# A change to a kernel

A Trainium2 kernel in Tile for eight cores. Each change is traced through the code before it is run; then its result is given, and at the end why.

## The inputs

From the reference program:

~~~python
kernel_name = 'mk_decoder_postln_d1_seqx_r4_a57417'
~~~

The reference program's inputs, by name, type and shape, before any split over the cores:

~~~text
x: bfloat16 [16, 256, 256]
ctx_1024: bfloat16 [16, 77, 256]
L0_attn_w_qkv: bfloat16 [768, 256]
L0_attn_w_out: bfloat16 [256, 256]
L0_attn_b_out: bfloat16 [256]
L0_xattn_Wq: bfloat16 [256, 256]
L0_xattn_bq: bfloat16 [256]
L0_xattn_Wk: bfloat16 [256, 256]
L0_xattn_bk: bfloat16 [256]
L0_xattn_Wv: bfloat16 [256, 256]
L0_xattn_bv: bfloat16 [256]
L0_ffn_ln1_weight: bfloat16 [256]
L0_ffn_ln1_bias: bfloat16 [256]
L0_ffn_ln2_weight: bfloat16 [256]
L0_ffn_ln2_bias: bfloat16 [256]
L0_ffn_qkv_weight: bfloat16 [384, 256]
L0_ffn_proj_weight: bfloat16 [256, 256]
L0_ffn_router_weight: bfloat16 [8, 256]
L0_ffn_moe_w1: bfloat16 [8, 256, 512]
L0_ffn_moe_w2: bfloat16 [8, 512, 256]
~~~

## The kernel

This version passes the check below.

~~~python
import numpy as np
import ml_dtypes
from concourse import mybir, bass
BF = mybir.dt.bfloat16
F32 = mybir.dt.float32
U32 = mybir.dt.uint32
AF = mybir.ActivationFunctionType
ALU = mybir.AluOpType
AX = mybir.AxisListType
EPS = 1e-5
ALL = [list(range(8))]
def input_shard_spec():
    b = ("core_a", "core_b", "hbm")
    return {"x": (b, None, None), "ctx_1024": (b, None, None)}
def _constants():
    p = np.arange(128)
    ident = np.eye(128)
    hmask = (p[:, None] // 16 == p[None, :] // 16).astype(np.float64)
    jt = np.arange(64) // 16
    kmask = np.where(p[:, None] < 64, 0.25, 1.0) * (p[:, None] // 16 % 4 == jt[None, :])
    seq = np.array([2 * (o % 8) + o // 8 for o in range(16)])
    neg = np.zeros((128, 128))
    neg[:16, :] = np.where(seq[:, None] > seq[p % 16][None, :], -1e30, 0.0)
    hot = np.zeros((128, 512))
    hot[:16, :] = np.arange(16)[:, None] == (np.arange(512)[None, :] % 16)
    cb = np.concatenate([hmask, kmask, neg, hot], 1).astype(ml_dtypes.bfloat16)
    eps = np.tile(np.array([[EPS, EPS * EPS, 1e-6, -1.0]]), (128, 1))
    iota = np.tile(np.arange(8)[None, :], (128, 1))
    cf = np.concatenate([eps, iota], 1).astype(np.float32)
    return ident.astype(ml_dtypes.bfloat16), cb, cf
def kernel(tc, ins, outs):
    nc = tc.nc
    out = outs[0]
    V, A, T, P, SP = nc.vector, nc.scalar, nc.tensor, nc.gpsimd, nc.sync
    id_np, cb_np, cf_np = _constants()
    id_d = nc.inline_tensor(id_np, name="id_tab")
    cb_d = nc.inline_tensor(cb_np, name="cb_tab")
    cf_d = nc.inline_tensor(cf_np, name="cf_tab")
    with (
        tc.sbuf_pool(name="sb", bufs=1) as sb,
        tc.sbuf_pool(name="wk", bufs=2) as wk,
        tc.psum_pool(name="ps", bufs=1) as pp,
    ):
        def psA(name, shape, dt=F32):
            return pp.tile(shape, dt, tag="A", bufs=3, name=name)
        def psH(name, shape, dt=F32):
            return pp.tile(shape, dt, tag="H", bufs=3, name=name)
        def psY(name, shape, dt=F32):
            return pp.tile(shape, dt, tag="Y", bufs=2, name=name)
        turn = [0]
        def psB(name, shape, dt=F32):
            turn[0] += 1
            return (psY if turn[0] % 5 in (2, 4) else psH)(name, shape, dt)
        t_in = sb.tile
        ident_t = t_in([128, 128], BF, name="ident")
        x_sb = t_in([128, 2, 2, 256], BF, name="x_sb")
        wkv = t_in([128, 4, 256], BF, name="wkv")
        wqq = t_in([128, 2, 256], BF, name="wqq")
        cb = t_in([128, 832], BF, name="cb")
        cf = t_in([128, 12], F32, name="cf")
        ctx = t_in([77, 2, 256], BF, name="ctx")
        wq = t_in([128, 2, 256], BF, name="wq")
        wkk = t_in([128, 2, 256], BF, name="wkk")
        wv = t_in([128, 2, 256], BF, name="wv")
        wo = t_in([128, 2, 256], BF, name="wo")
        vec = t_in([10, 128], BF, name="vec")
        brow = t_in([1, 2, 256], BF, name="brow")
        wf = t_in([128, 3, 256], BF, name="wf")
        wp = t_in([128, 2, 256], BF, name="wp")
        wr = t_in([8, 256], BF, name="wr")
        w1 = t_in([128, 8, 2, 512], BF, name="w1")
        w2 = t_in([128, 8, 4, 256], BF, name="w2")
        def rows(k):
            return ins[k].rearrange("(t p) c -> p t c", p=128)
        A.dma_start(out=ident_t[:], in_=id_d[:, :])
        SP.dma_start(out=x_sb[:, 0], in_=ins["x"][:, 0:128, :].rearrange("s p c -> p s c"))
        A.dma_start(out=wkv[:], in_=rows("L0_attn_w_qkv")[:, 2:6])
        SP.dma_start(out=x_sb[:, 1], in_=ins["x"][:, 128:256, :].rearrange("s p c -> p s c"))
        A.dma_start(out=wqq[:], in_=rows("L0_attn_w_qkv")[:, 0:2])
        SP.dma_start(out=cf[:], in_=cf_d[:, :])
        SP.dma_start(out=cb[:], in_=cb_d[:, :])
        SP.dma_start(out=wo[:], in_=rows("L0_attn_w_out"))
        SP.dma_start(out=wkk[:], in_=rows("L0_xattn_Wk"))
        SP.dma_start(out=wq[:], in_=rows("L0_xattn_Wq"))
        SP.dma_start(out=ctx[:], in_=ins["ctx_1024"].rearrange("s k c -> k s c"))
        P.dma_start(out=brow[:, 0, :], in_=ins["L0_attn_b_out"].rearrange("(o c) -> o c", o=1))
        for i, k in enumerate(["L0_xattn_bq", "L0_ffn_ln1_weight", "L0_ffn_ln1_bias", "L0_ffn_ln2_weight", "L0_ffn_ln2_bias"]):
            P.dma_start(out=vec[2 * i:2 * i + 2, :], in_=ins[k].rearrange("(t p) -> t p", p=128))
        P.dma_start(out=brow[:, 1, :], in_=ins["L0_xattn_bv"].rearrange("(o c) -> o c", o=1))
        SP.dma_start(out=wv[:], in_=rows("L0_xattn_Wv"))
        SP.dma_start(out=wf[:], in_=rows("L0_ffn_qkv_weight"))
        SP.dma_start(out=wp[:], in_=rows("L0_ffn_proj_weight"))
        SP.dma_start(out=wr[:], in_=ins["L0_ffn_router_weight"][:, :])
        for e in range(0, 8, 2):
            SP.dma_start(out=w1[:, e:e + 2], in_=ins["L0_ffn_moe_w1"][e:e + 2].rearrange("e (t p) f -> p e t f", p=128))
            SP.dma_start(out=w2[:, e:e + 2], in_=ins["L0_ffn_moe_w2"][e:e + 2].rearrange("e (t p) c -> p e t c", p=128))
        ident = ident_t[:]
        hmask = cb[:, 0:128]
        kmask = cb[:, 128:192]
        negm = cb[0:16, 192:320]
        hot = cb[0:16, 320:832]
        eps1 = cf[:, 0:1]
        eps2 = cf[:, 1:2]
        eps6 = cf[:, 2:3]
        neg1 = cf[:, 3:4]
        iota8 = cf[:, 4:12]
        A.preload_act_table_set("natural_log_exp_and_others")
        wz = t_in([128, 256], BF, name="wz")
        V.memset(wz[:], 0.5)
        onest = t_in([128, 512], BF, name="onest")
        V.memset(onest[:], 1.0)
        ones = onest[0:1, 0:128]
        mhalf = t_in([128, 8], F32, name="mhalf")
        P.memset(mhalf[:], -0.5)
        ebase = t_in([128, 8], F32, name="ebase")
        P.memset(ebase[:], float(np.e))
        identf_t = t_in([128, 128], F32, name="identf")
        P.tensor_copy(identf_t[:], ident)
        identf = identf_t[:]
        pw = psA("pw", [128, 256])
        for i in range(14):
            T.matmul(pw[:], wz[:, 0:128], wz[:], start=True, stop=True)
        nr = [t_in([128, 2, 256], BF, name=f"nr{h}") for h in range(2)]
        xr = [t_in([128, 2, 256], F32, name=f"xr{h}") for h in range(2)]
        every = [[t_in([128, 8, 256], BF, name=f"every{h}{s}") for s in range(2)] for h in range(2)]
        ev = [0]
        def evac(o, i):
            ev[0] ^= 1
            if ev[0]:
                V.tensor_copy(o, i)
            else:
                A.copy(o, i)
        with tc.collective(
            replica_groups=ALL,
            shared_outs=[t[:] for t in (*nr, *xr, *every[0], *every[1])],
            sems=9,
        ) as cc:
            xT = t_in([128, 2, 512], BF, name="xT")
            for h in range(2):
                pt = psA("pt", [128, 2, 256], BF)
                for s in range(2):
                    for kt in range(2):
                        T.transpose(pt[:, kt, s * 128:(s + 1) * 128], x_sb[:, h, s, kt * 128:(kt + 1) * 128], ident)
                evac(xT[:, :, h * 256:(h + 1) * 256], pt[:])
            wkvT = t_in([128, 2, 512], BF, name="wkvT")
            for kt in range(2):
                pt = psB("ptw", [128, 512], BF)
                for o in range(4):
                    T.transpose(pt[:, o * 128:(o + 1) * 128], wkv[:, o, kt * 128:(kt + 1) * 128], ident)
                evac(wkvT[:, kt, :], pt[:])
            wqT = t_in([128, 2, 256], BF, name="wqT")
            pt = psB("ptw", [128, 2, 256], BF)
            for kt in range(2):
                for o in range(2):
                    T.transpose(pt[:, kt, o * 128:(o + 1) * 128], wqq[:, o, kt * 128:(kt + 1) * 128], ident)
            evac(wqT[:], pt[:])
            def elu1(dst, src):
                e = wk.tile([128, 512], BF, name="elu_e", tag="elu_e")
                A.activation(e[:], src, AF.Exp, bias=neg1)
                V.scalar_tensor_tensor(dst, e[:], 1.0, src, ALU.min, ALU.max)
            k_sb = [t_in([128, 2, 256], BF, name=f"k_sb{h}") for h in range(2)]
            v_sb = [t_in([128, 2, 256], BF, name=f"v_sb{h}") for h in range(2)]
            qT = t_in([128, 2, 512], BF, name="qT")
            for h in range(2):
                pk = psB("pk", [128, 512])
                T.matmul(pk[:], ones, onest[0:1, :], start=True, stop=False, skip_group_check=True)
                for s in range(2):
                    t = (2 * h + s) * 128
                    for kt in range(2):
                        T.matmul(pk[:, s * 256:(s + 1) * 256], xT[:, kt, t:t + 128], wkvT[:, kt, 0:256], start=False, stop=kt == 1, skip_group_check=True)
                elu1(k_sb[h][:].rearrange("p s c -> p (s c)"), pk[:])
            for h in range(2):
                pvv = psA("pvv", [128, 2, 256])
                for s in range(2):
                    t = (2 * h + s) * 128
                    for kt in range(2):
                        T.matmul(pvv[:, s, :], xT[:, kt, t:t + 128], wkvT[:, kt, 256:512], start=kt == 0, stop=kt == 1)
                evac(v_sb[h][:], pvv[:])
            for h in range(2):
                pq = psB("pq", [128, 2, 256])
                T.matmul(pq[:].rearrange("p a t -> p (a t)"), ones, onest[0:1, :], start=True, stop=False, skip_group_check=True)
                for hh in range(2):
                    for kt in range(2):
                        T.matmul(pq[:, hh, :], wqT[:, kt, hh * 128:(hh + 1) * 128], xT[:, kt, h * 256:(h + 1) * 256], start=False, stop=kt == 1, skip_group_check=True)
                elu1(qT[:, h], pq[:].rearrange("p a t -> p (a t)"))
            pks = psA("pks", [128, 4, 128])
            pkv = psA("pkv", [128, 4, 128])
            for dst, rhs in ((pks, None), (pkv, v_sb)):
                for s in range(2):
                    for hh in range(2):
                        c = slice(hh * 128, (hh + 1) * 128)
                        for h in range(2):
                            r = onest[:, 0:128] if rhs is None else rhs[h][:, s, c]
                            T.matmul(dst[:, 2 * s + hh, :], k_sb[h][:, s, c], r, start=h == 0, stop=h == 1)
            ksm = t_in([128, 4, 128], BF, name="ksm")
            kvm = t_in([128, 4, 128], BF, name="kvm")
            V.tensor_tensor(ksm[:], pks[:], hmask.unsqueeze(1).to_broadcast([128, 4, 128]), ALU.mult)
            V.tensor_tensor(kvm[:], pkv[:], hmask.unsqueeze(1).to_broadcast([128, 4, 128]), ALU.mult)
            oT = t_in([128, 2, 2, 256], BF, name="oT")
            def linear(h, ps):
                pd = ps("pd", [128, 2, 2, 128])
                pn = ps("pn", [128, 2, 2, 128])
                for i, (dst, m) in enumerate(((pd, ksm), (pn, kvm))):
                    for hh in range(2):
                        for s in range(2):
                            t = (2 * hh + s) * 128
                            T.matmul(dst[:, hh, s, :], m[:, 2 * s + hh, :], qT[:, h, t:t + 128], start=True, stop=True)
                    if i == 0:
                        yield
                yield
                z = wk.tile([128, 512], F32, name="z", tag="z")
                A.activation(z[:], pd[:].rearrange("p a s t -> p (a s t)"), AF.Ln, bias=eps6)
                A.activation(z[:], z[:], AF.Exp, scale=-1.0)
                yield
                V.tensor_tensor(oT[:, h].rearrange("p a t -> p (a t)"), pn[:].rearrange("p a s t -> p (a s t)"), z[:], ALU.mult)
            woT = t_in([128, 2, 256], BF, name="woT")
            wvT = t_in([128, 2, 256], BF, name="wvT")
            def transposed(src, dst):
                pt = psY("ptw", [128, 2, 256], BF)
                for kt in range(2):
                    for o in range(2):
                        T.transpose(pt[:, kt, o * 128:(o + 1) * 128], src[:, o, kt * 128:(kt + 1) * 128], ident)
                A.copy(dst[:], pt[:])
            ctxT = t_in([128, 2, 154], BF, name="ctxT")
            vT = t_in([128, 10], F32, name="vT")
            vTb = t_in([128, 10], BF, name="vTb")
            mth = t_in([128, 2, 256], BF, name="mth")
            mtl = t_in([128, 2, 256], BF, name="mtl")
            vvh = t_in([128, 2], BF, name="vvh")
            vvl = t_in([128, 2], BF, name="vvl")
            gh = t_in([128, 2, 154], BF, name="gh")
            gl = t_in([128, 2, 154], BF, name="gl")
            vrh = t_in([1, 154], BF, name="vrh")
            vrl = t_in([1, 154], BF, name="vrl")
            def key_prep():
                transposed(wo, woT)
                pt = psH("ptw", [128, 2, 2, 78], BF)
                for kt in range(2):
                    for s in range(2):
                        T.transpose(pt[:, kt, s, 0:77], ctx[:, s, kt * 128:(kt + 1) * 128], ident[0:77, 0:77])
                V.tensor_copy(ctxT[:].rearrange("p a (s k) -> p a s k", s=2), pt[:, :, :, 0:77])
                pt = psH("ptw", [128, 10], BF)
                T.transpose(pt[:], vec[:, :], ident[0:10, 0:10])
                V.tensor_copy(vTb[:], pt[:])
                V.tensor_copy(vT[:], pt[:])
                yield
                pm = psH("pm", [128, 2, 256])
                for ct in range(2):
                    for d in range(2):
                        T.matmul(pm[:, ct, :], wkk[:, d, ct * 128:(ct + 1) * 128], wq[:, d, :], start=d == 0, stop=d == 1)
                yield
                A.copy(mth[:], pm[:])
                yield
                V.tensor_tensor(mtl[:], pm[:], mth[:], ALU.subtract)
                yield
                puv = psH("puv", [128, 2])
                for ct in range(2):
                    for d in range(2):
                        T.matmul(puv[:, ct:ct + 1], wkk[:, d, ct * 128:(ct + 1) * 128], vTb[:, d:d + 1], start=d == 0, stop=d == 1)
                pg = psH("pg", [128, 2, 154])
                for ct in range(2):
                    n = 0
                    for w in (mth, mtl):
                        for c2 in range(2):
                            T.matmul(pg[:, ct, :], w[:, c2, ct * 128:(ct + 1) * 128], ctxT[:, c2, :], start=n == 0, stop=n == 3)
                            n += 1
                yield
                A.copy(gh[:], pg[:])
                yield
                V.tensor_copy(vvh[:], puv[:])
                V.tensor_tensor(vvl[:], puv[:], vvh[:], ALU.subtract)
                V.tensor_tensor(gl[:], pg[:], gh[:], ALU.subtract)
                yield
                pr = psH("pr", [1, 154])
                n = 0
                for w in (vvh, vvl):
                    for c2 in range(2):
                        T.matmul(pr[:], w[:, c2:c2 + 1], ctxT[:, c2, :], start=n == 0, stop=n == 3)
                        n += 1
                yield
                A.copy(vrh[:], pr[:])
                V.tensor_tensor(vrl[:], pr[:], vrh[:], ALU.subtract)
            def moments(srcs, nm):
                n = len(srcs)
                st = wk.tile([128, n, 6], F32, name="st" + nm, tag="st", bufs=4)
                mv = wk.tile([128, n, 2], F32, name="mv" + nm, tag="mv", bufs=6)
                for i, src in enumerate(srcs):
                    V.bn_stats(st[:, i, :], src)
                    V.bn_aggr(mv[:, i, :], st[:, i, :])
                return mv
            def neg_mr(mv, r, nm):
                nb = wk.tile([128, 2, 1], F32, name="nb" + nm, tag="nb", bufs=4)
                V.scalar_tensor_tensor(nb[:], mv[:, :, 0:1], -1.0, r, ALU.mult, ALU.mult)
                return nb
            x2f = t_in([128, 2, 2, 256], F32, name="x2f")
            ns = [t_in([128, 2, 256], BF, name=f"ns{h}") for h in range(2)]
            xs = [t_in([128, 2, 256], F32, name=f"xs{h}") for h in range(2)]
            vh = t_in([77, 2, 256], BF, name="vh")
            vl = t_in([77, 2, 256], BF, name="vl")
            def value_prep():
                transposed(wv, wvT)
                yield
                pv = psY("pv", [77, 2, 256])
                for s in range(2):
                    for c2 in range(2):
                        T.matmul(pv[:, s, :], ctxT[:, c2, s * 77:(s + 1) * 77], wvT[:, c2, :], start=c2 == 0, stop=False)
                    T.matmul(pv[:, s, :], onest[0:1, 0:77], brow[:, 1, :], start=False, stop=True)
                A.copy(vh[:], pv[:])
                yield
                V.tensor_tensor(vl[:], pv[:], vh[:], ALU.subtract)
            def send(h):
                cc.remote_dma_broadcast_einops(nr[h][:], ns[h][:], remote_sem=cc.sems[2 * h], rearrange="R (b S) t c -> S (R b) t c")
                cc.remote_dma_broadcast_einops(xr[h][:], xs[h][:], remote_sem=cc.sems[2 * h + 1], rearrange="R (b S) t c -> S (R b) t c")
                cc.wait_inc(cc.sems[2 * h], 16, acquire=[nr[h][:]])
                cc.wait_inc(cc.sems[2 * h + 1], 16, acquire=[xr[h][:]])
            def stage2(h, ps):
                py = [ps("py", [128, 256]) for s in range(2)]
                for s in range(2):
                    T.matmul(py[s][:], ident, x_sb[:, h, s, :], start=True, stop=False)
                    T.matmul(py[s][:], ones, brow[:, 0, :], start=False, stop=False)
                    for hh in range(2):
                        T.matmul(py[s][:], oT[:, h, hh, s * 128:(s + 1) * 128], woT[:, hh, :], start=False, stop=hh == 1)
                yield
                mv = moments([py[0][:], py[1][:]], "1")
                yield
                r = wk.tile([128, 2, 1], F32, name="r1", tag="r1")
                A.activation(r[:], mv[:, :, 1:2], AF.Ln, bias=eps1)
                A.activation(r[:], r[:], AF.Exp, scale=-0.5)
                yield
                nb = neg_mr(mv, r[:], "1")
                yield
                V.tensor_scalar(x2f[:, h, 0, :], py[0][:], mv[:, 0, 0:1], r[:, 0], ALU.subtract, ALU.mult)
                A.activation(x2f[:, h, 1, :], py[1][:], AF.Identity, bias=nb[:, 1], scale=r[:, 1])
                yield
                px = ps("px", [128, 2, 2, 128])
                for s in range(2):
                    for kt in range(2):
                        T.transpose(px[:, s, kt, :], x2f[:, h, s, kt * 128:(kt + 1) * 128], identf)
                yield
                xh = wk.tile([128, 2, 2, 128], BF, name="xh", tag="xh")
                xl = wk.tile([128, 2, 2, 128], BF, name="xl", tag="xl")
                A.copy(xh[:], px[:])
                yield
                V.tensor_tensor(xl[:], px[:], xh[:], ALU.subtract)
                yield
                pc = ps("pc", [128, 2, 80])
                for s in range(2):
                    k = slice(s * 77, (s + 1) * 77)
                    T.matmul(pc[:, s, 0:77], ones, vrh[:, k], start=True, stop=False)
                    T.matmul(pc[:, s, 0:77], ones, vrl[:, k], start=False, stop=False)
                    for a, g in ((xh, gh), (xh, gl), (xl, gh)):
                        for kt in range(2):
                            T.matmul(pc[:, s, 0:77], a[:, s, kt, :], g[:, kt, k], start=False, stop=a is xl and kt == 1)
                yield
                nmx = wk.tile([128, 2], F32, name="nmx", tag="nmx")
                V.tensor_reduce(nmx[:], pc[:, :, 0:77], AX.X, ALU.max, negate=True)
                yield
                pe = wk.tile([128, 2, 77], BF, name="pe", tag="pe")
                sm = wk.tile([128, 2], F32, name="sm", tag="sm")
                for s in range(2):
                    A.activation(pe[:, s, :], pc[:, s, 0:77], AF.Exp, bias=nmx[:, s:s + 1], accum_out=sm[:, s:s + 1])
                yield
                rs = wk.tile([128, 2], F32, name="rsm", tag="rsm")
                V.reciprocal(rs[:], sm[:])
                yield
                ppt = ps("ppt", [77, 2, 128], BF)
                for s in range(2):
                    T.transpose(ppt[:, s, :], pe[:, s, :], ident)
                yield
                pT = wk.tile([77, 2, 128], BF, name="pT", tag="pT")
                V.tensor_copy(pT[:], ppt[:])
                yield
                po = ps("po", [128, 2, 256])
                for s in range(2):
                    T.matmul(po[:, s, :], pT[:, s, :], vh[:, s, :], start=True, stop=False)
                    T.matmul(po[:, s, :], pT[:, s, :], vl[:, s, :], start=False, stop=True)
                yield
                y2 = wk.tile([128, 2, 256], F32, name="y2", tag="y2")
                for s in range(2):
                    V.scalar_tensor_tensor(y2[:, s, :], po[:, s, :], rs[:, s:s + 1], x2f[:, h, s, :], ALU.mult, ALU.add)
                yield
                mv = moments([y2[:, 0, :], y2[:, 1, :]], "2")
                yield
                r = wk.tile([128, 4, 1], F32, name="r2", tag="r2")
                A.activation(r[:, 0:2], mv[:, :, 1:2], AF.Ln, bias=eps1)
                A.activation(r[:, 2:4], mv[:, :, 1:2], AF.Ln, bias=eps2, scale=1.0 + EPS)
                A.activation(r[:], r[:], AF.Exp, scale=-0.5)
                yield
                for s in range(2):
                    V.tensor_scalar(ns[h][:, s, :], y2[:, s, :], mv[:, s, 0:1], r[:, 2 + s], ALU.subtract, ALU.mult)
                for s in range(2):
                    P.tensor_scalar(xs[h][:, s, :], y2[:, s, :], mv[:, s, 0:1], r[:, s], ALU.subtract, ALU.mult)
                yield
                send(h)
            wqf = t_in([128, 2, 256], BF, name="wqf")
            wkvp = t_in([128, 2, 576], BF, name="wkvp")
            wpp = t_in([128, 2, 256], BF, name="wpp")
            wpT = t_in([64, 4, 256], BF, name="wpT")
            wrT = t_in([128, 2, 8], F32, name="wrT")
            def third_prep():
                for kt in range(2):
                    pt = psY("ptw", [128, 384], BF)
                    for o in range(3):
                        T.transpose(pt[:, o * 128:(o + 1) * 128], wf[:, o, kt * 128:(kt + 1) * 128], ident)
                    for ih in range(2):
                        A.mul(
                            wqf[:, kt, ih * 128:(ih + 1) * 128].rearrange("p (i j d) -> p i j d", i=2, j=4),
                            pt[:, 0:256].rearrange("p (j ih i d) -> p ih i j d", j=4, ih=2, i=2)[:, ih],
                            0.25,
                        )
                    diag = wkvp[:, kt, :].rearrange("p (j x) -> p j x", x=144)[:, :, 0:128].rearrange("p j (a y) -> p j a y", a=2)[:, :, :, 0:16]
                    A.copy(diag, pt[:, 256:384].rearrange("p (a j d) -> p j a d", a=2, j=4))
                    yield
                pt = psY("ptw", [64, 4, 256], BF)
                for i in range(4):
                    for o in range(2):
                        T.transpose(pt[:, i, o * 128:(o + 1) * 128], wpp[:, o, i * 64:(i + 1) * 64], ident)
                A.copy(wpT[:], pt[:])
                yield
                pt = psY("ptw", [128, 2, 8], BF)
                for kt in range(2):
                    T.transpose(pt[:, kt, :], wr[:, kt * 128:(kt + 1) * 128], ident[0:8, 0:8])
                V.tensor_copy(wrT[:], pt[:])
            P.memset(wkvp[:], 0.0)
            for o in range(2):
                P.tensor_copy(wpp[:, o, :].rearrange("p (i j d) -> p j i d", i=4, j=4), wp[:, o, :].rearrange("p (j i d) -> p j i d", j=4, i=4))
            l2T = [t_in([128, 2, 256], BF, name=f"l2T{h}") for h in range(2)]
            acc = [t_in([128, 2, 256], F32, name=f"acc{h}") for h in range(2)]
            gw = [t_in([128, 2, 8], F32, name=f"gw{h}") for h in range(2)]
            def pow_rstd(mv, nm):
                n = mv.shape[1]
                ve = wk.tile([128, n, 1], F32, name="ve" + nm, tag="ve" + nm)
                r = wk.tile([128, n, 1], F32, name="r" + nm, tag="r" + nm)
                V.tensor_scalar(ve[:], mv[:, :, 1:2], EPS, None, ALU.add)
                P.tensor_tensor(r[:], ve[:], mhalf[:, 0:n].unsqueeze(2), ALU.pow)
                return r
            def act_rstd(mv, nm):
                r = wk.tile([128, 1, 1], F32, name="ra" + nm, tag="ra" + nm)
                A.activation(r[:], mv[:, :, 1:2], AF.Ln, bias=eps1)
                A.activation(r[:], r[:], AF.Exp, scale=-0.5)
                return r
            def attn(h):
                p1 = psH if h else psA
                tT = wk.tile([128, 2, 256], BF, name="tT", tag="tT")
                pts = []
                for kt in range(2):
                    pt = p1("pnt", [128, 256], BF)
                    for sl in range(2):
                        T.transpose(pt[:, sl * 128:(sl + 1) * 128], nr[h][:, sl, kt * 128:(kt + 1) * 128], ident)
                    pts.append(pt)
                yield
                for kt in range(2):
                    o = tT[:, kt, :].rearrange("p (b l r) -> p l r b", b=16, l=2)
                    i = pts[kt][:].rearrange("p (l r b) -> p l r b", l=2, r=8)
                    w, b = vT[:, 2 + kt:3 + kt], vT[:, 4 + kt:5 + kt]
                    if kt or h:
                        A.activation(o, i, AF.Identity, bias=b, scale=w)
                    else:
                        V.tensor_scalar(o, i, w, b, ALU.mult, ALU.add)
                yield
                pk = [p1("pk3", [128, 2, 256]) for u in range(2)]
                pq = [psY("pq3", [128, 2, 128]) for u in range(2)]
                for u in range(2):
                    for ih in range(2):
                        for kt in range(2):
                            T.matmul(pq[u][:, ih, :], wqf[:, kt, ih * 128:(ih + 1) * 128], tT[:, kt, u * 128:(u + 1) * 128], start=kt == 0, stop=kt == 1)
                for j in range(4):
                    for kt in range(2):
                        T.matmul(pk[j // 2][:, j % 2, :], wkvp[:, kt, j * 128:(j + 1) * 128], tT[:, kt, :], start=kt == 0, stop=kt == 1)
                yield
                q3 = wk.tile([64, 16, 2, 2, 16], BF, name="q3", tag="q3")
                for u in range(2):
                    for il in range(2):
                        o = q3[:, 8 * u:8 * u + 8, :, il, :].rearrange("p b a s -> p a b s")
                        i = pq[u][64 * il:64 * il + 64].rearrange("p a (b s) -> p a b s", b=8)
                        A.copy(o, i)
                yield
                kv = wk.tile([128, 16, 4, 16], BF, name="kv", tag="kv")
                for u in range(2):
                    o = kv[:, :, 2 * u:2 * u + 2, :].rearrange("p b j t -> p j b t")
                    i = pk[u][:].rearrange("p j (b t) -> p j b t", b=16)
                    if u or h:
                        A.copy(o, i)
                    else:
                        V.tensor_copy(o, i)
                yield
                pS = p1("pS", [128, 512])
                T.matmul(pS[:], negm, hot, start=True, stop=False, skip_group_check=True)
                for b in range(16):
                    lhs = q3[:, b].rearrange("p a l s -> p (a l s)")
                    pb = 64 * (b // 2 % 2)
                    cg = 64 * (b // 4 * 2 + b % 2)
                    T.matmul(pS[pb:pb + 64, cg:cg + 64], lhs, kv[0:64, b].rearrange("p j t -> p (j t)"), start=False, stop=True, skip_group_check=True)
                yield
                pV = psY("pV", [128, 8, 64], BF)
                for g in range(8):
                    T.transpose(pV[:, g, :], kv[64:128, 2 * g:2 * g + 2].rearrange("p b j t -> p (b j t)"), ident[64:128, 64:128])
                vb = wk.tile([128, 8, 64], BF, name="vb", tag="vb")
                A.copy(vb[:], pV[:])
                yield
                S3 = pS[:].rearrange("p (g t) -> p g t", t=16)
                mx = wk.tile([128, 32], F32, name="mx", tag="mx")
                V.tensor_reduce(mx[:], S3, AX.X, ALU.max)
                yield
                sd = wk.tile([128, 512], F32, name="sd", tag="sd")
                V.tensor_tensor(sd[:].rearrange("p (g t) -> p g t", t=16), S3, mx[:].unsqueeze(2).to_broadcast([128, 32, 16]), ALU.subtract)
                yield
                se = wk.tile([128, 512], BF, name="se", tag="se")
                se3 = se[:].rearrange("p (g t) -> p g t", t=16)
                A.activation(se[:], sd[:], AF.Exp)
                yield
                ssum = wk.tile([128, 32], F32, name="ssum", tag="ssum")
                V.tensor_reduce(ssum[:], se3, AX.X, ALU.add)
                V.reciprocal(ssum[:], ssum[:])
                yield
                pb3 = wk.tile([128, 512], BF, name="pb3", tag="pb3")
                V.tensor_tensor(pb3[:].rearrange("p (g t) -> p g t", t=16), se3, ssum[:].unsqueeze(2).to_broadcast([128, 32, 16]), ALU.mult)
                yield
                pT3 = wk.tile([128, 512], BF, name="pT3", tag="pT3")
                for u in range(2):
                    pP = psA("pP", [128, 256], BF)
                    for g in range(2):
                        c = (2 * u + g) * 128
                        T.transpose(pP[:, g * 128:(g + 1) * 128], pb3[:, c:c + 128], ident)
                    if u:
                        A.copy(pT3[:, 256:512], pP[:])
                    else:
                        V.tensor_copy(pT3[:, 0:256], pP[:])
                yield
                aT = wk.tile([64, 4, 16, 16], BF, name="aT", tag="aT")
                for r in range(2):
                    pO = psA("pO", [64, 8, 64])
                    rr = slice(64 * r, 64 * r + 64)
                    for g in range(8):
                        T.matmul(pO[:, g, :], vb[rr, g, :], pT3[rr, g * 64:(g + 1) * 64], start=True, stop=True)
                    src = pO[:].rearrange("p g (i s) -> p i s g", i=4)
                    dst = aT[:].rearrange("p i s (g r) -> p r i s g", r=2)[:, r]
                    if r:
                        A.copy(dst, src)
                    else:
                        V.tensor_copy(dst, src)
                yield
                mvs, rr2, n2s, l2fs, pls, hids = [], [], [], [], [], []
                pfs = [psA("pf", [128, 256]) for sl in range(2)]
                for sl in range(2):
                    for i in range(4):
                        lhs = aT[:, i, sl * 8:(sl + 1) * 8, :].rearrange("p s b -> p (s b)")
                        T.matmul(pfs[sl][:], lhs, wpT[:, i, :], start=i == 0, stop=i == 3)
                def hidden(sl):
                    hid = wk.tile([128, 256], F32, name="hid", tag="hid", bufs=3)
                    V.tensor_tensor(hid[:], pfs[sl][:], xr[h][:, sl, :], ALU.add)
                    hids.append(hid)
                def stats(sl):
                    mv = moments([hids[sl][:]], "3")
                    rr2.append(pow_rstd(mv, "3") if h or sl else act_rstd(mv, "3"))
                    P.tensor_tensor(acc[h][:, sl, :], hids[sl][:], xr[h][:, sl, :], ALU.add)
                    mvs.append(mv)
                def normed(sl):
                    n2 = wk.tile([128, 256], F32, name="n2", tag="n2")
                    V.tensor_scalar(n2[:], hids[sl][:], mvs[sl][:, 0, 0:1], rr2[sl][:, 0], ALU.subtract, ALU.mult)
                    pl = [psA("pl", [128, 128]) for kt in range(2)]
                    for kt in range(2):
                        T.transpose(pl[kt][:], n2[:, kt * 128:(kt + 1) * 128], identf)
                    return pl
                hidden(0)
                stats(0)
                yield
                hidden(1)
                yield
                for sl in range(2):
                    pl = normed(sl)
                    yield
                    if sl == 0:
                        stats(1)
                        yield
                    c = slice(sl * 128, (sl + 1) * 128)
                    l2f = wk.tile([128, 2, 128], F32, name="l2f", tag="l2f")
                    for kt in range(2):
                        w, b = vT[:, 6 + kt:7 + kt], vT[:, 8 + kt:9 + kt]
                        if kt:
                            A.activation(l2T[h][:, kt, c], pl[kt][:], AF.Identity, bias=b, scale=w)
                        else:
                            V.tensor_scalar(l2T[h][:, kt, c], pl[kt][:], w, b, ALU.mult, ALU.add)
                    yield
                    for kt in range(2):
                        w, b = vT[:, 6 + kt:7 + kt], vT[:, 8 + kt:9 + kt]
                        V.tensor_scalar(l2f[:, kt, :], pl[kt][:], w, b, ALU.mult, ALU.add)
                    yield
                    pr = psA("prr", [128, 8])
                    for kt in range(2):
                        T.matmul(pr[:], l2f[:, kt, :], wrT[:, kt, :], start=kt == 0, stop=kt == 1)
                    lg = wk.tile([128, 8], F32, name="lg", tag="lg")
                    V.tensor_copy(lg[:], pr[:])
                    m8 = wk.tile([128, 8], F32, name="m8", tag="m8")
                    i8 = wk.tile([128, 8], U32, name="i8", tag="i8")
                    V.max_with_indices(m8[:], i8[:], lg[:])
                    yield
                    ge = wk.tile([128, 8], F32, name="ge", tag="ge")
                    gd = wk.tile([128, 8], F32, name="gd", tag="gd")
                    gs = wk.tile([128, 1], F32, name="gs", tag="gs")
                    V.tensor_scalar(ge[:], m8[:], m8[:, 0:1], None, ALU.subtract)
                    A.activation(ge[:], ge[:], AF.Tanh, scale=0.5)
                    V.tensor_scalar(gd[:], ge[:], -1.0, 1.0, ALU.mult, ALU.add)
                    V.reciprocal(gd[:], gd[:])
                    V.scalar_tensor_tensor(ge[:], ge[:], 1.0, gd[:], ALU.add, ALU.mult)
                    V.tensor_reduce(gs[:], ge[:], AX.X, ALU.add)
                    V.reciprocal(gs[:], gs[:])
                    f2 = wk.tile([128, 2], F32, name="f2", tag="f2")
                    V.tensor_copy(f2[:], i8[:, 0:2])
                    V.tensor_scalar(ge[:, 0:2], ge[:, 0:2], gs[:], None, ALU.mult)
                    g1 = wk.tile([128, 8], F32, name="g1", tag="g1")
                    V.tensor_scalar(g1[:], iota8, f2[:, 0:1], ge[:, 0:1], ALU.is_equal, ALU.mult)
                    V.tensor_scalar(gw[h][:, sl, :], iota8, f2[:, 1:2], ge[:, 1:2], ALU.is_equal, ALU.mult)
                    V.tensor_tensor(gw[h][:, sl, :], gw[h][:, sl, :], g1[:], ALU.add)
                    yield
            def moe_up(h, sl, e):
                c = slice(sl * 128, (sl + 1) * 128)
                ph = psH("ph", [128, 4, 128])
                for ft in range(4):
                    for kt in range(2):
                        T.matmul(ph[:, ft, :], w1[:, e, kt, ft * 128:(ft + 1) * 128], l2T[h][:, kt, c], start=kt == 0, stop=kt == 1)
                hs = wk.tile([128, 4, 128], BF, name="hs", tag="hs", bufs=7)
                A.activation(hs[:], ph[:], AF.Gelu_apprx_tanh)
                return hs
            def moe_down(h, sl, e, hs, spare=False):
                py = (psH if spare else psY)("pyy", [128, 256])
                for ft in range(4):
                    T.matmul(py[:], hs[:, ft, :], w2[:, e, ft, :], start=ft == 0, stop=ft == 3)
                V.scalar_tensor_tensor(acc[h][:, sl, :], py[:], gw[h][:, sl, e:e + 1], acc[h][:, sl, :], ALU.mult, ALU.add)
            def finish(h, sl):
                fo = t_in([128, 256], BF, name=f"fo{h}{sl}")
                mv = moments([acc[h][:, sl, :]], "4")
                last = h == 1 and sl == 1
                r = act_rstd(mv, "4") if last else pow_rstd(mv, "4")
                V.tensor_scalar(fo[:], acc[h][:, sl, :], mv[:, 0, 0:1], r[:, 0], ALU.subtract, ALU.mult)
                ev_t = every[h][sl]
                k = 4 + 2 * h + sl
                view = out.rearrange("(R l) (q b r) c -> l q R b (r c)", l=2, q=2, r=8)[sl, h]
                parts = [(slice(0, 64), cc.sems[k], SP), (slice(64, 128), cc.sems[8], A)] if last else [(slice(0, 128), cc.sems[k], SP)]
                for c, sem, _ in parts:
                    cc.remote_dma_broadcast_einops(ev_t[c], fo[c], remote_sem=sem, repeat="R p c -> S p R c")
                for c, sem, eng in parts:
                    cc.wait_inc(sem, 16, acquire=[ev_t[c]])
                    eng.dma_start(out=view[c.start // 16:c.stop // 16], in_=ev_t[c].rearrange("p r c -> p (r c)"))
            def fill(n, src=None):
                for i in range(n):
                    T.matmul(pwf[:], wz[:, 0:128], (wz[:] if src is None else src), start=True, stop=True)
            E = mybir.EngineType
            L, G = attn(0), attn(1)
            F, S = stage2(0, psA), stage2(1, psH)
            K, W, X = key_prep(), value_prep(), third_prep()
            n0, n1 = linear(0, psA), linear(1, psY)
            def go(*gs):
                for g in gs:
                    next(g, None)
            def lead(n=1):
                go(*[L] * n)
            def lag(n=1):
                go(*[G] * n)
            units = [(h, sl, e) for h in range(2) for sl in range(2) for e in range(8)]
            with tc.manual_schedule(engines={E.PE, E.Activation, E.DVE}):
                go(K, n0, K, n0, n0)
                go(n1, n0, K, K)
                go(n1, F, K)
                go(F, F)
                go(n1, n1)
                go(F, F)
                go(K, K, S, F)
                go(K, F, K)
                go(S, W, F)
                go(F, S, S, F, F)
                go(W, S, F)
                go(F, F)
                go(W, S, X, F)
                go(F, S, F)
                go(S, F, S, F, F)
                pwf = psY("pwf", [128, 256])
                go(S, S, S, X, S, S, X)
                fill(3, ns[0][:, 1, :])
                go(L, L)
                go(S, S, X)
                go(L, S, L, S, L)
                go(S, S)
                fill(2)
                go(L, L, L)
                fill(5)
                go(L, G, L, G)
                fill(5)
                go(L, G, L, G)
                fill(2)
                go(L, G)
                fill(2)
                go(L)
                fill(2)
                go(L)
                A.preload_act_table_set("gelu_apprx_tanh_and_others")
                fill(8)
                go(L, L)
                fill(2)
                go(L, L)
                live = [(units[0], moe_up(*units[0]))]
                live.append((units[1], moe_up(*units[1])))
            with tc.manual_schedule(engines={E.PE}):
                with tc.high_priority(offset=300):
                    lead(2)
                live.append((units[2], moe_up(*units[2])))
                with tc.high_priority(offset=300):
                    lead(2)
                live.append((units[3], moe_up(*units[3])))
                plan = [3, 1, 1, 1, 0, 1, 1, 1, 1, 2, 1] + [1] * 30
                def step(i, u):
                    if u is not None:
                        live.append((u, moe_up(*u)))
                        if u == units[-1]:
                            A.preload_act_table_set("natural_log_exp_and_others")
                    lead(1)
                    (h, sl, e), hs = live.pop(0)
                    moe_down(h, sl, e, hs, u is None and e in (5, 7))
                    if e == 7:
                        finish(h, sl)
                    lag(plan[i])
                for i, u in enumerate(units[4:-1]):
                    step(i, u)
            with tc.manual_schedule(engines={E.PE, E.Activation}):
                for i, u in enumerate([units[-1]] + [None] * 4):
                    step(27 + i, u)
~~~

## The check

Each version is built for the chip and then run in the instruction-level simulator with its race detector on. The run must end, and the outputs must be finite and agree with the reference within bounds. A version can fail by a data race, a semaphore race, a deadlock, NaN or inf, wrong values, a read of memory that it has not written, or a refusal by the build. The simulator fills memory that was never written with NaN and refuses most reads of bytes that still belong to an earlier tile. Tile gives a tile its slot at its first write; tiles of one tag take their slots in the order in which the code first writes them, while other ready work may be reordered; a deadlock over slots is found when the kernel is built.

## Change 1, to the kernel above

~~~diff
--- before.py
+++ after.py
@@ -215,8 +215,8 @@
                 V.tensor_tensor(oT[:, h].rearrange("p a t -> p (a t)"), pn[:].rearrange("p a s t -> p (a s t)"), z[:], ALU.mult)
             woT = t_in([128, 2, 256], BF, name="woT")
             wvT = t_in([128, 2, 256], BF, name="wvT")
-            def transposed(src, dst):
-                pt = psY("ptw", [128, 2, 256], BF)
+            def transposed(src, dst, ps):
+                pt = ps("ptw", [128, 2, 256], BF)
                 for kt in range(2):
                     for o in range(2):
                         T.transpose(pt[:, kt, o * 128:(o + 1) * 128], src[:, o, kt * 128:(kt + 1) * 128], ident)
@@ -233,7 +233,7 @@
             vrh = t_in([1, 154], BF, name="vrh")
             vrl = t_in([1, 154], BF, name="vrl")
             def key_prep():
-                transposed(wo, woT)
+                transposed(wo, woT, psY)
                 pt = psH("ptw", [128, 2, 2, 78], BF)
                 for kt in range(2):
                     for s in range(2):
@@ -265,10 +265,11 @@
                             T.matmul(pg[:, ct, :], w[:, c2, ct * 128:(ct + 1) * 128], ctxT[:, c2, :], start=n == 0, stop=n == 3)
                             n += 1
                 yield
-                A.copy(gh[:], pg[:])
-                yield
                 V.tensor_copy(vvh[:], puv[:])
                 V.tensor_tensor(vvl[:], puv[:], vvh[:], ALU.subtract)
+                yield
+                A.copy(gh[:], pg[:])
+                yield
                 V.tensor_tensor(gl[:], pg[:], gh[:], ALU.subtract)
                 yield
                 pr = psH("pr", [1, 154])
@@ -286,6 +287,7 @@
                 mv = wk.tile([128, n, 2], F32, name="mv" + nm, tag="mv", bufs=6)
                 for i, src in enumerate(srcs):
                     V.bn_stats(st[:, i, :], src)
+                for i in range(n):
                     V.bn_aggr(mv[:, i, :], st[:, i, :])
                 return mv
             def neg_mr(mv, r, nm):
@@ -298,7 +300,7 @@
             vh = t_in([77, 2, 256], BF, name="vh")
             vl = t_in([77, 2, 256], BF, name="vl")
             def value_prep():
-                transposed(wv, wvT)
+                transposed(wv, wvT, psH)
                 yield
                 pv = psY("pv", [77, 2, 256])
                 for s in range(2):
@@ -346,11 +348,13 @@
                 pc = ps("pc", [128, 2, 80])
                 for s in range(2):
                     k = slice(s * 77, (s + 1) * 77)
-                    T.matmul(pc[:, s, 0:77], ones, vrh[:, k], start=True, stop=False)
+                    for a, g in ((xh, gh), (xh, gl)):
+                        for kt in range(2):
+                            T.matmul(pc[:, s, 0:77], a[:, s, kt, :], g[:, kt, k], start=g is gh and kt == 0, stop=False)
+                    T.matmul(pc[:, s, 0:77], ones, vrh[:, k], start=False, stop=False)
                     T.matmul(pc[:, s, 0:77], ones, vrl[:, k], start=False, stop=False)
-                    for a, g in ((xh, gh), (xh, gl), (xl, gh)):
-                        for kt in range(2):
-                            T.matmul(pc[:, s, 0:77], a[:, s, kt, :], g[:, kt, k], start=False, stop=a is xl and kt == 1)
+                    for kt in range(2):
+                        T.matmul(pc[:, s, 0:77], xl[:, s, kt, :], gh[:, kt, k], start=False, stop=kt == 1)
                 yield
                 nmx = wk.tile([128, 2], F32, name="nmx", tag="nmx")
                 V.tensor_reduce(nmx[:], pc[:, :, 0:77], AX.X, ALU.max, negate=True)
@@ -410,7 +414,8 @@
                         )
                     diag = wkvp[:, kt, :].rearrange("p (j x) -> p j x", x=144)[:, :, 0:128].rearrange("p j (a y) -> p j a y", a=2)[:, :, :, 0:16]
                     A.copy(diag, pt[:, 256:384].rearrange("p (a j d) -> p j a d", a=2, j=4))
-                    yield
+                    if kt:
+                        yield
                 pt = psY("ptw", [64, 4, 256], BF)
                 for i in range(4):
                     for o in range(2):
@@ -642,9 +647,10 @@
                 for c, sem, eng in parts:
                     cc.wait_inc(sem, 16, acquire=[ev_t[c]])
                     eng.dma_start(out=view[c.start // 16:c.stop // 16], in_=ev_t[c].rearrange("p r c -> p (r c)"))
+            warm = []
             def fill(n, src=None):
                 for i in range(n):
-                    T.matmul(pwf[:], wz[:, 0:128], (wz[:] if src is None else src), start=True, stop=True)
+                    T.matmul(warm[-1][:], wz[:, 0:128], (wz[:] if src is None else src), start=True, stop=True)
             E = mybir.EngineType
             L, G = attn(0), attn(1)
             F, S = stage2(0, psA), stage2(1, psH)
@@ -660,28 +666,36 @@
             units = [(h, sl, e) for h in range(2) for sl in range(2) for e in range(8)]
             with tc.manual_schedule(engines={E.PE, E.Activation, E.DVE}):
                 go(K, n0, K, n0, n0)
-                go(n1, n0, K, K)
-                go(n1, F, K)
+                go(n1, n0, K)
+                go(n1, W, n1)
+                go(F, K, K, W)
+                go(F, F, K)
+                go(F, F, n1)
+                go(K, K)
+                go(W)
+                go(F, K, S, F, F, K)
+                go(F, S)
+                warm.append(psY("pwe", [128, 256]))
+                fill(4)
+                go(F, F, S, S)
+                go(F, F, F)
+                fill(2)
+                go(S)
                 go(F, F)
-                go(n1, n1)
+                go(S, X, F)
+                go(S, F, S)
                 go(F, F)
-                go(K, K, S, F)
-                go(K, F, K)
-                go(S, W, F)
-                go(F, S, S, F, F)
-                go(W, S, F)
-                go(F, F)
-                go(W, S, X, F)
-                go(F, S, F)
-                go(S, F, S, F, F)
-                pwf = psY("pwf", [128, 256])
-                go(S, S, S, X, S, S, X)
-                fill(3, ns[0][:, 1, :])
+                go(S, X, X)
+                warm.append(psH("pwf", [128, 256]))
+                fill(2)
+                go(S, S, S)
+                fill(2, ns[0][:, 1, :])
                 go(L, L)
                 go(S, S, X)
-                go(L, S, L, S, L)
+                go(L, L)
+                go(S, S, S, S)
+                go(L)
                 go(S, S)
-                fill(2)
                 go(L, L, L)
                 fill(5)
                 go(L, G, L, G)
~~~

### Trace

1. The hunks in order.
   - `transposed` takes `ps`. `key_prep` passes `psY` and `value_prep` passes `psH`, so the `wv` transposes move from tag Y to tag H.
   - `key_prep`: `vvh`/`vvl` move ahead of `gh`, with one more yield (9 steps become 10).
   - `moments`: all `bn_stats` run first, then all `bn_aggr`.
   - `pc` in `stage2`: the xh matmuls come first and carry the start flag, then vrh/vrl, then xl.
   - `third_prep`: no yield after kt=0, so 3 steps instead of 4.
   - `fill` writes `warm[-1]`. `pwe` (Y) is new, and `pwf` moves from Y to H.
   - The schedule list is rewritten for PE, Activation and DVE.

2. The new order is numbered per generator.
   - K1 n0.1 K2 n0.2 n0.3
   - n1.1 n0.4 K3
   - n1.2 W1 n1.3
   - F1 K4 K5 W2
   - F2 F3 K6
   - F4 F5 n1.4
   - K7 K8, W3
   - F6 K9 S1 F7 F8 K10
   - F9 S2, pwe, fill 4
   - F10 F11 S3 S4
   - F12 F13 F14, fill 2
   - S5, F15 F16
   - S6 X1 F17
   - S7 F18 S8
   - F19 F20
   - S9 X2 X3, pwf, fill 2
   - S10–S12, fill 2
   - L1 L2, S13 S14, X (exhausted)
   - L3 L4, S15–S18, L5, S19 S20, L6–L8

   Totals are K 10, n0 4, n1 4, W 3, F 20, S 20, X 3. Every generator finishes. `next(g, None)` absorbs the extra X. L has made five steps before `go(L, L, L)`, as 2+3 did before.

3. Is anything read before it is written in this order?
   - F1 reads `oT[:,0]` (n0.4) and `woT` (K1).
   - S1 reads `oT[:,1]`, written in n1.4 two lines earlier.
   - K5 reads `mth` (K3), `mtl` (K4), and `vTb` and `ctxT` (K1).
   - K9 reads `vvh, vvl` (K6).
   - F9 reads `gh` (K7), `gl` (K8), `vrh, vrl` (K10), `xh` (F7) and `xl` (F8). K10 stands directly before F9.
   - W2 needs `ctxT` (K1) and `wvT` (W1). F15 needs `vh` (W2) and `vl` (W3).
   - L3 needs `wqf`/`wkvp` (X1). Later L steps need `wpT` (X2) and `wrT` (X3).
   - `fill(2, ns[0][:, 1, :])` comes after F19, and its operand is [128,256] like `wz`.
   
   All of these close.

4. Tag Y has two slots; could a first write wait for a release that comes later in PE, Activation or DVE order? `psB` sends turns 2, 4 and 7 to Y (`ptw`, `pk`, `pq`).
   - K1's `ptw` is freed by its own `A.copy`.
   - n1's `pd` is freed by n1.3 and `pn` by n1.4.
   - `pv` at W2 takes `pd`'s slot, and n1.3 is already issued.
   - `pwe` takes `pn`'s slot, freed by n1.4 well before. `pv` is freed by W3.
   - X1 writes two `ptw` tiles. The first takes `pv`'s slot. The second takes `pwe`'s or the first `ptw`'s, and both fills into `pwe` precede X1 on PE.
   - X2 and X3 evacuate within their own step.
   - L3 needs two `pq3` slots, and nothing in Y is live at that point.
   
   There is no cycle. Moving `pwf` out of Y leaves Y less loaded than before.

5. Tag H has three slots.
   - K1's two tiles are freed in K1.
   - `pm` is freed at K4. W1's `ptw` is freed by its own `A.copy`.
   - K5 writes `puv` and `pg` after K4, so three slots suffice.
   - K9 `pr` takes the remaining slot.
   - S1 then writes `py` twice while `pr` is still live, because K10 comes after S1. The two other slots must come from `puv` (last read K6) and `pg` (last read K8). Both are earlier, so the fit is exactly three.
   - S6 `px` takes `pr`'s slot after K10.
   - S9 `pc` takes a `py` slot after S5.
   - `pwf` takes the other `py` slot.
   - S13 `ppt` takes `px`'s slot, since S8 is done. S15 `po` takes `pc`'s, since S11 is done.

   Suppose `pwf` keeps its slot through the last fill. G1 then writes two `pnt`, freed by G2, and G3 writes two `pk3`: two slots beside `pwf`. G takes five steps before the fills end, so G6's `pS` and every `moe_up` follow. This closes even on the strictest reading.

6. Tag A: n0 `pd`/`pn` are freed by n0.3 and n0.4 before F1. F1 writes two `py`, F6 `px` takes the third slot, F9 `pc` follows F5, F13 `ppt` follows F8, and F15 `po` follows F11. L1's two `pnt` come after F16. Clean.

7. Does the new `pc` grouping break accumulation? For s=0, the first matmul is xh·gh at kt=0 with `start=g is gh and kt == 0`, which is True. The next three matmuls have start False, then come vrh, vrl, and xl at kt=0 and kt=1, with stop on the last. For s=1 the start clears written bits over the same 2 KiB bank. The Trainium skill's PSUM page says the start flag clears bits and not data, and the s=0 group is already complete, so its sums stay. The start matmul covers all 128 partitions and the same 77 columns as its followers. The terms are the same eight, and only fp32 rounding order changes. Columns 77..79 are still not read, since every reader slices 0:77.

8. `moments`: with n=2, both st rows are written before their aggregates, and slices 0 and 1 of `st` and `mv` are distinct. With n=1 the order is unchanged. The `st` (4) and `mv` (6) buffers hold: F2's `mv` is last read at F5, S2's at S5, and F17/S17 follow.

9. Two-slot SBUF tags: `r1`, `xh`, `xl`, `pe`, `sm`, `rsm`, `pT`, `y2` and `r2` have one F and one S tile each, so none waits for a third. The L tags are untouched.

10. Operands: a BF16 `ptw` of [128,2,256] is 1 KiB and fits one bank of H. Its transposes write bf16 in runs of even length. `pwe` is written by PE only, as `pwf` was. `K6` reads `puv` and `K7` reads `pg`, which are separate tiles in separate banks, and Tile orders each against its matmuls.

11. Collectives: F20 sends half 0 before L1 reads `nr[0]`. S20 precedes G1, the first reader of `nr[1]`. All cores run the same order, and the semaphores and counts are unchanged.

12. Weighing: the tightest new spot is S1, which fills H with `pr` still live. It closes because K6 and K8 are issued before it. The moved `gh`/`vrh` chain closes with K10 ahead of F9. No fault was found, so the forecast is that the check is passed.

Verdict before the run: it passes the check (chance of passing: 92 in 100).

### Result

The version passed the check.

## Why change 1 passed

A near version deadlocked:

~~~text
concourse.bass_interp.DeadlockException: Deadlock detected!
Tile ptw_379 (needed by I-380, InstMatmult from kernel.py::222) is waiting for a slot of tag 'Y' of pool 'ps' (bufs=2); all of that tag's slots are held by pd_367, pn_368.
If the tiles on a line above must be live at the same time, raise bufs= for their tag or give some of them another tag.
Core 0, ins I-381, InstMatmult from kernel.py::222 deadlocked waiting for instruction I-380, InstMatmult from kernel.py::222 to start in instruction I-381
Core 0, ins I-382, InstMatmult from kernel.py::222 deadlocked waiting for instruction I-380, InstMatmult from kernel.py::222 to start in instruction I-382
[cut]
~~~

From that version to this one:

~~~diff
--- before.py
+++ after.py
@@ -216,6 +216,6 @@
             woT = t_in([128, 2, 256], BF, name="woT")
             wvT = t_in([128, 2, 256], BF, name="wvT")
-            def transposed(src, dst):
-                pt = psY("ptw", [128, 2, 256], BF)
+            def transposed(src, dst, ps):
+                pt = ps("ptw", [128, 2, 256], BF)
                 for kt in range(2):
                     for o in range(2):
@@ -234,5 +234,5 @@
             vrl = t_in([1, 154], BF, name="vrl")
             def key_prep():
-                transposed(wo, woT)
+                transposed(wo, woT, psY)
                 pt = psH("ptw", [128, 2, 2, 78], BF)
                 for kt in range(2):
@@ -301,5 +301,5 @@
             vl = t_in([77, 2, 256], BF, name="vl")
             def value_prep():
-                transposed(wv, wvT)
+                transposed(wv, wvT, psH)
                 yield
                 pv = psY("pv", [77, 2, 256])
~~~

The riskiest place is `go(n1, W, n1)`. By then n1 has written `pd` and `pn` with `ps` = `psY`, and tag Y has `bufs=2`. The n1 step that reads `pd`, the `AF.Ln` activation, stands after W. The `V.tensor_tensor` that reads `pn` comes still later, at `go(F, F, n1)`.

W's first step transposes `wv` and evacuates it with `A.copy(dst[:], pt[:])`. If that tile is of tag Y, its first transpose needs a slot that only the later reads release. `manual_schedule` keeps the code's order on PE, Activation and DVE, so the `AF.Ln` activation stands behind the copy, the copy waits for the transposes, and the transposes wait for the slot. That is a cycle.

The near version's message names it: `ptw_379` waits for tag 'Y', "all of that tag's slots are held by pd_367, pn_368". Its `transposed` called `psY` for `wv` too; the printed lines change only that.

`transposed(wv, wvT, psH)` breaks the cycle. Tag H has three slots, and of its tiles only `pm` is still live at that point: it was written at K2 and its last reader, `mtl`, comes at K4. The kernel before the change kept W behind the end of n1, so there `psY` was safe. The rule of a slot at first write comes from the stated check, and the message shows both slots of tag 'Y' still held by `pd` and `pn`.

On a chip. No chip run of this version is shown, and a pass in the simulator leaves that open.

The trace in hindsight. The deciding facts are in steps 4 and 5. Step 4 has `pd` "freed by n1.3" and `pn` by n1.4, with no Y tile first written between n1.2 and n1.3. Step 5 puts W1's `ptw` in H and has it released by its own copy. What the trace left out is why the tile had to leave Y: at W1 both Y slots are held. It named S1 as the tightest spot, which is also full (`pr` and two `py` in three slots) and closes with K6 and K8 issued earlier. The pass settles the slot order for H, Y and A as scheduled. No step rested on left-out lines."}

To carry over. When a manual schedule moves a step that first writes a PSUM tile in between the steps of another generator, list which tiles of that tag are live there and whether their last readers come later in the fixed engine orders.
